# A change to a kernel

A Trainium2 kernel in Tile for eight cores. Each change is traced through the code before it is run; then its result is given, and at the end why.

## The inputs

From the reference program:

~~~python
kernel_name = 'mk_cond_seq_d2_seqx_r4_2e5cb8'
~~~

The reference program's inputs, by name, type and shape, before any split over the cores:

~~~text
x: bfloat16 [2, 1024, 256]
cond_2048: bfloat16 [2, 512]
mask_BxS_ff1: bfloat16 [2, 1024]
mask_BxSx1_fk1: bfloat16 [2, 1024, 1]
L0_cond_norm_w: bfloat16 [256]
L0_cond_norm_b: bfloat16 [256]
L0_cond_q_w: bfloat16 [256, 256]
L0_cond_q_b: bfloat16 [256]
L0_cond_k_w: bfloat16 [256, 256]
L0_cond_k_b: bfloat16 [256]
L0_cond_v_w: bfloat16 [256, 256]
L0_cond_v_b: bfloat16 [256]
L0_cond_emb_w: bfloat16 [512, 512]
L0_cond_emb_b: bfloat16 [512]
L0_cond_sb_norm_w: bfloat16 [256]
L0_cond_sb_norm_b: bfloat16 [256]
L0_cond_out_w: bfloat16 [256, 256]
L0_cond_out_b: bfloat16 [256]
L1_cond_ln_w: bfloat16 [256]
L1_cond_ln_b: bfloat16 [256]
L1_cond_Wq: bfloat16 [256, 256]
L1_cond_bq: bfloat16 [256]
L1_cond_Wk: bfloat16 [256, 256]
L1_cond_bk: bfloat16 [256]
L1_cond_Wv: bfloat16 [256, 256]
L1_cond_bv: bfloat16 [256]
L1_cond_W_emb: bfloat16 [512, 512]
L1_cond_b_emb: bfloat16 [512]
L1_cond_ln2_w: bfloat16 [256]
L1_cond_ln2_b: bfloat16 [256]
L1_cond_W_out: bfloat16 [256, 256]
L1_cond_b_out: bfloat16 [256]
~~~

## The kernel

This version passes the check below.

~~~python
import ml_dtypes
import numpy as np
from concourse import bass, mybir
from concourse.kernels.custom_comms.operand import DstId, remote_transfer
from concourse.libnrt import PhysicalAddress, get_dma_mask_from_physical, logical_to_physical_core_id
AF = mybir.ActivationFunctionType
OP = mybir.AluOpType
AX = mybir.AxisListType
ET = mybir.EngineType
F32 = mybir.dt.float32
I32 = mybir.dt.int32
BF = mybir.dt.bfloat16
EPS = 1e-5
SHIFT = 24.0
GROUPS = [list(range(8))]
def input_shard_spec():
    return {
        "x": ("core_a", None, None),
        "cond_2048": ("core_a", None),
        "mask_BxS_ff1": ("core_a", None),
        "mask_BxSx1_fk1": ("core_a", None, None),
    }
def chip_of(arm):
    rank = arm.logical % 8
    phys = lambda r: logical_to_physical_core_id(arm.logical - rank + r, arm.node_id_4, trn_type="TRN2")
    assert phys(rank) == int(arm) % 128 and all(phys(r) // 8 == phys(rank) // 8 for r in range(8))
    return rank, phys(rank), phys
def run(*gens):
    res = [None] * len(gens)
    live = list(range(len(gens)))
    while live:
        for i in list(live):
            try:
                next(gens[i])
            except StopIteration as e:
                res[i] = e.value
                live.remove(i)
    return res
def stagger(first, second, extras):
    order = [(0, 3), (1, 2), (0, 1), (1, 1), (0, 1), (1, 1), (0, 1), (1, 1), (0, 1), (1, 1), (2, 1), (0, 1), (1, 1), (2, 1), (0, 1), (1, 1), (0, 1), (1, 1), (0, 1), (1, 1), (0, 3), (1, 3)]
    gens = [first, second]
    for i, n in order:
        for _ in range(n):
            extras.pop(0)() if i == 2 else next(gens[i])
    return run(first, second)
def kernel(tc, ins, outs):
    nc = tc.nc
    x, out = ins["x"], outs[0]
    pid_sp = nc.sync.partition_id()
    ctab = np.zeros((128, 134), np.float32)
    ctab[:, 0:128] = np.eye(128)
    for p in range(128):
        ctab[p, 128 + (p // 16) % 2] = 1.0
        ctab[p, 130 + p // 32] = 1.0
    const_dram = nc.inline_tensor(ctab.astype(ml_dtypes.bfloat16), name="ctab")
    with (
        tc.sbuf_pool(name="w", bufs=1) as wp,
        tc.sbuf_pool(name="a", bufs=2) as ap,
        tc.psum_pool(name="pss", bufs=2) as pss,
        tc.psum_pool(name="psa", bufs=2) as psa,
        tc.psum_pool(name="psm", bufs=2) as psm,
        tc.manual_schedule(engines={ET.PE, ET.Activation, ET.DVE, ET.SP, ET.Pool}),
    ):
        def bank(name, dt=F32):
            return psm.tile([128, 512] if dt == F32 else [128, 1024], dt, name=name, tag="m")
        def abank(name, dt=F32):
            return psa.tile([128, 512] if dt == F32 else [128, 1024], dt, name=name, tag="acc")
        def sbank(name, dt=F32):
            return pss.tile([128, 1024] if dt == F32 else [128, 2048], dt, name=name, tag="s")
        wq = wp.tile([128, 2, 256], BF, name="wq")
        wk = wp.tile([128, 2, 256], BF, name="wk")
        wv = wp.tile([128, 2, 256], BF, name="wv")
        ct = wp.tile([128, 134], BF, name="ct")
        pcv = lambda w: w.rearrange("(c p) n -> p c n", p=128)
        nc.gpsimd.dma_start(out=wq[:], in_=pcv(ins["L0_cond_q_w"][:, :]))
        nc.gpsimd.dma_start(out=wk[:], in_=pcv(ins["L0_cond_k_w"][:, :]))
        nc.gpsimd.dma_start(out=wv[:], in_=pcv(ins["L0_cond_v_w"][:, :]))
        ident, par, ind = ct[:, 0:128], ct[:, 128:130], ct[:, 130:134]
        xq = [wp.tile([128, 2, 256], BF, name=f"xq{i}") for i in range(4)]
        def xload(i):
            nc.sync.dma_start(out=xq[i][:], in_=x[0, bass.ds(((pid_sp + i) & 3) * 256, 256), :].rearrange("(t p) d -> p t d", p=128))
        xload(0)
        rows1 = wp.tile([6, 128], BF, name="rows1")
        nc.scalar.dma_start(out=ct[:], in_=const_dram[:, :])
        for i, k in enumerate(["L0_cond_norm_w", "L0_cond_norm_b", "L0_cond_q_b"]):
            nc.scalar.dma_start(out=rows1[2 * i:2 * i + 2, :], in_=ins[k][:].rearrange("(c p) -> c p", p=128))
        rowsm = wp.tile([8, 128], BF, name="rowsm")
        for i in range(4):
            o = ((pid_sp + i) & 3) * 256
            nc.sync.dma_start(out=rowsm[2 * i:2 * i + 2, :], in_=ins["mask_BxS_ff1"][0, bass.ds(o, 256)].rearrange("(t p) -> t p", p=128))
        xload(1)
        def brow(name):
            t = wp.tile([128, 256], BF, name="b_" + name)
            nc.sync.dma_start(out=t[:], in_=ins[name][:].partition_broadcast(128))
            return t
        vb = brow("L0_cond_v_b")
        xload(2)
        xload(3)
        rows2 = wp.tile([26, 128], BF, name="rows2")
        r = 0
        rix = {}
        for k, ap_ in [("cond", ins["cond_2048"][0])] + [(k, ins[k][:]) for k in [
                "L0_cond_emb_b", "L0_cond_sb_norm_w", "L0_cond_sb_norm_b",
                "L1_cond_ln_w", "L1_cond_ln_b", "L1_cond_bq", "L1_cond_b_emb", "L1_cond_ln2_w", "L1_cond_ln2_b"]]:
            n = ap_.shape[0] // 128
            nc.sync.dma_start(out=rows2[r:r + n, :], in_=ap_.rearrange("(c p) -> c p", p=128))
            rix[k] = r
            r += n
        m1row = wp.tile([2, 128], BF, name="m1row")
        nc.sync.dma_start(out=m1row[:], in_=ins["mask_BxSx1_fk1"][0, bass.ds((pid_sp & 3) * 256, 256), 0].rearrange("(t p) -> t p", p=128))
        def wload(name, nk):
            t = wp.tile([128, nk, ins[name].shape[1]], BF, name="w_" + name)
            nc.sync.dma_start(out=t[:], in_=pcv(ins[name][:, :]))
            return t
        we0 = wload("L0_cond_emb_w", 4)
        wo0 = wload("L0_cond_out_w", 2)
        ob0 = brow("L0_cond_out_b")
        we1 = wload("L1_cond_W_emb", 4)
        wk1 = wload("L1_cond_Wk", 2)
        wv1 = wload("L1_cond_Wv", 2)
        wq1 = wload("L1_cond_Wq", 2)
        bv1 = brow("L1_cond_bv")
        wo1 = wload("L1_cond_W_out", 2)
        bo1 = brow("L1_cond_b_out")
        zt = wp.tile([128, 512], BF, name="zt")
        nc.vector.memset(zt[:], 0.0)
        act0 = wp.tile([1, 1], F32, name="act0")
        nc.vector.memset(act0[:], 0.0)
        nc.scalar.activation(act0[:], act0[:], AF.Exp)
        vt = wp.tile([128, 8, 16, 17], BF, name="vt")
        v1 = wp.tile([128, 2, 8, 33], BF, name="v1")
        nc.gpsimd.memset(v1[:, :, :, 32:33], 1.0)
        def g_rstd(src, name):
            s6 = ap.tile([128, 6], F32, name="s6_" + name, tag="s6", bufs=4)
            mv = ap.tile([128, 2], F32, name="mv_" + name, tag="mv", bufs=8)
            ve = ap.tile([128, 1], F32, name="ve_" + name, tag="ve", bufs=4)
            hv = ap.tile([128, 1], F32, name="hv_" + name, tag="hv", bufs=4)
            yi = ap.tile([128, 1], I32, name="yi_" + name, tag="yi", bufs=4)
            nc.vector.bn_stats(s6[:], src)
            yield
            nc.vector.bn_aggr(mv[:], s6[:])
            yield
            nc.vector.tensor_scalar(ve[:], mv[:, 1:2], EPS, None, OP.add)
            yield
            nc.vector.tensor_scalar(hv[:], mv[:, 1:2], EPS, -0.5, OP.add, OP.mult)
            nc.vector.tensor_scalar(yi[:], ve[:].bitcast(I32), -0.5, float(0x5F3759DF), OP.mult, OP.add)
            yield
            y = yi[:].bitcast(F32)
            for it in range(2):
                a = ap.tile([128, 1], F32, name=f"na{it}_" + name, tag="na", bufs=4)
                y2 = ap.tile([128, 1], F32, name=f"ny{it}_" + name, tag=f"ny{it}", bufs=8)
                nc.vector.scalar_tensor_tensor(a[:], y, hv[:], y, OP.mult, OP.mult)
                yield
                nc.vector.scalar_tensor_tensor(y2[:], a[:], 1.5, y, OP.add, OP.mult)
                yield
                y = y2[:]
            return mv[:, 0:1], y
        def g_norm(src, name):
            mean, rs = yield from g_rstd(src, name)
            xh = ap.tile([128, 256], BF, name="xh_" + name, tag="xh", bufs=6)
            nc.vector.tensor_scalar(xh[:], src, mean, rs, OP.subtract, OP.mult)
            yield
            return xh
        def g_bn(srcs, name):
            T = len(srcs)
            mv = wp.tile([128, T, 2], F32, name="mvb_" + name)
            s6s = []
            for t in range(T):
                s6 = ap.tile([128, 6], F32, name=f"s6b_{name}{t}", tag="s6b", bufs=4)
                nc.vector.bn_stats(s6[:], srcs[t])
                s6s.append(s6)
                yield
            for t in range(T):
                nc.vector.bn_aggr(mv[:, t, :], s6s[t][:])
                yield
            return mv
        def pool_rstd(mv, T, name):
            sm = lambda n, dt=F32: wp.tile([128, T], dt, name=f"{n}_{name}")
            ve, hv, yi, a, nm = sm("bve"), sm("bhv"), sm("byi", I32), sm("ba"), sm("bnm")
            g = nc.gpsimd
            g.tensor_scalar(ve[:], mv[:, :, 1], EPS, None, OP.add)
            g.tensor_scalar(hv[:], mv[:, :, 1], EPS, -0.5, OP.add, OP.mult)
            g.tensor_scalar(yi[:], ve[:].bitcast(I32), -0.5, float(0x5F3759DF), OP.mult, OP.add)
            y = yi[:].bitcast(F32)
            for it in range(2):
                y2 = sm(f"by{it}")
                g.tensor_tensor(a[:], y, y, OP.mult)
                g.tensor_tensor(a[:], a[:], hv[:], OP.mult)
                g.tensor_scalar(a[:], a[:], 1.5, None, OP.add)
                g.tensor_tensor(y2[:], a[:], y, OP.mult)
                y = y2[:]
            return y
        def warm(n, name, cols=512):
            w = sbank("warm" + name)
            for _ in range(n):
                nc.tensor.matmul(w[:, 0:cols], lhsT=zt[:, 0:128], rhs=zt[:, 0:cols], start=True, stop=True)
        nw = lambda c: c1[:, c:c + 1]
        nb = lambda c: c1[:, 2 + c:3 + c]
        qb = lambda c: c1[:, 4 + c:5 + c]
        qp = wp.tile([128, 2, 2, 8, 128], BF, name="qp")
        nc.vector.memset(qp[:, 0], 0.0)
        nc.gpsimd.memset(qp[:, 1], 0.0)
        kT = wp.tile([128, 2, 8, 128], BF, name="kT")
        parb = par.unsqueeze(2).to_broadcast([128, 2, 128])
        warm(6, "0")
        c1 = wp.tile([128, 6], F32, name="c1")
        pt = bank("pt_r1", BF)
        nc.tensor.transpose(pt[:, 0:6], rows1[:], ident[0:6, 0:6])
        warm(5, "1")
        mcol = wp.tile([128, 8], F32, name="mcol")
        kw = wp.tile([128, 8], F32, name="kw")
        vbm = wp.tile([128, 8, 256], BF, name="vbm")
        xTo = [[wp.tile([128, 128], BF, name=f"xTo{t}{c}") for c in range(2)] for t in range(2)]
        def v_evac(m, pv):
            nc.vector.scalar_tensor_tensor(vt[:, m, :, 0:16], pv.rearrange("p (h d) -> p h d", h=16), mcol[:, m:m + 1], vbm[:, m, :].rearrange("p (h d) -> p h d", h=16), OP.mult, OP.add)
        def own_tp(t, xh, alloc, act):
            tp = [alloc(f"tpo{t}{c}", BF) for c in range(2)]
            for c in range(2):
                nc.tensor.transpose(tp[c][:, 0:128], xh[:, c * 128:c * 128 + 128], ident)
            if act:
                nc.scalar.activation(xTo[t][0][:], tp[0][:, 0:128], AF.Identity, bias=nb(0), scale=nw(0))
            else:
                nc.vector.tensor_scalar(xTo[t][0][:], tp[0][:, 0:128], nw(0), nb(0), OP.mult, OP.add)
            nc.scalar.activation(xTo[t][1][:], tp[1][:, 0:128], AF.Identity, bias=nb(1), scale=nw(1))
        def own_mm(t, c, w, p):
            for k in range(2):
                nc.tensor.matmul(p[:, 0:128], lhsT=w[:, k, c * 128:c * 128 + 128], rhs=xTo[t][k][:], start=k == 0, stop=k == 1)
        def own_qmm(t, c, alloc):
            pq = alloc(f"pqo{t}{c}")
            own_mm(t, c, wq, pq)
            return pq
        def own_qev(t, c, pq, split):
            q2 = ap.tile([128, 2, 128], BF, name=f"q2{t}{c}", tag="q2")
            nc.vector.scalar_tensor_tensor(q2[:], pq[:, 0:128].unsqueeze(1).to_broadcast([128, 2, 128]), qb(c), parb, OP.add, OP.mult)
            for i in range(4):
                o, s_ = qp[32 * i:32 * i + 32, t, c, 2 * i:2 * i + 2, :], q2[32 * i:32 * i + 32]
                if split[i] == "a":
                    nc.scalar.activation(o, s_, AF.Copy)
                else:
                    nc.vector.tensor_copy(o, s_)
        def own_q(t, c, alloc, split):
            own_qev(t, c, own_qmm(t, c, alloc), split)
        def own_vmm(t):
            pv = bank(f"pvo{t}")
            for k in range(2):
                nc.tensor.matmul(pv[:, 0:256], lhsT=xTo[t][k][:], rhs=wv[:, k, :], start=k == 0, stop=k == 1)
            return pv
        def own_vev(t, pv):
            v_evac(t, pv[:, 0:256])
        def g_c1():
            for _ in range(3):
                yield
            nc.vector.tensor_copy(c1[:], pt[:, 0:6])
        def masks():
            pm = abank("pt_m", BF)
            nc.tensor.transpose(pm[:, 0:8], rowsm[:], ident[0:8, 0:8])
            nc.vector.tensor_copy(mcol[:], pm[:, 0:8])
            nc.vector.tensor_scalar(kw[:], mcol[:], -1.0, 1.0e6, OP.add, OP.mult)
            nc.scalar.activation(kw[:], kw[:], AF.Exp)
        def masks2():
            nc.vector.tensor_tensor(mcol[:], mcol[:], kw[:], OP.mult)
            nc.gpsimd.tensor_copy(vt[:, :, :, 16], kw[:].unsqueeze(2).to_broadcast([128, 8, 16]))
            for m in range(2):
                nc.gpsimd.tensor_scalar(vbm[:, m, :], vb[:], mcol[:, m:m + 1], 0.0, OP.mult, OP.add)
        seq = [(p, t) for p, t in [(0, 0), (0, 1), (1, 0), (1, 1), (2, 0), (3, 0), (2, 1), (3, 1)]]
        units = [(t, 2 * p + ml, c) for p, t in seq for ml in range(2) for c in range(2)]
        NU = len(units)
        stile = {}
        acc = [None, None]
        seen = [0, 0]
        def emit_s(k):
            t, m, c = units[k]
            s = sbank(f"s{k}").rearrange("p (j a n) -> p j a n", j=2, a=4)
            stile[k] = s
            for j in range(2):
                r = slice(64 * j, 64 * j + 64)
                nc.tensor.matmul(s[:, j], lhsT=kT[r, c, m, :], rhs=qp[r, t, c, 4 * j:4 * j + 4, :], start=True, stop=True)
        def emit_exp(k):
            s = stile.pop(k)
            pe = ap.tile([128, 8, 128], BF, name=f"p{k}", tag="pe", bufs=4)
            nc.scalar.activation(pe[:].rearrange("p a n -> p (a n)"), s.rearrange("p a b n -> p (a b n)"), AF.Exp, bias=-SHIFT)
            return pe
        def emit_pv(k, pe):
            t, m, c = units[k]
            if acc[t] is None:
                acc[t] = abank(f"acc{t}")
            seen[t] += 1
            for j in range(8):
                h = 8 * c + j
                nc.tensor.matmul(acc[t][:, 17 * h:17 * h + 17], lhsT=pe[:, j, :], rhs=vt[:, m, h, :], start=seen[t] == 1 and j == 0, stop=seen[t] >= 15, skip_group_check=True)
        def xh_of(p, mv, rs, o):
            xhs = []
            for t in range(2):
                xh = ap.tile([128, 256], BF, name=f"xh_p{p}{t}", tag="xh", bufs=6)
                nc.vector.tensor_scalar(xh[:], xq[p][:, t, :], mv[:, o + t, 0:1], rs[:, o + t:o + t + 1], OP.subtract, OP.mult)
                xhs.append(xh)
            return xhs
        def vbm_of(p):
            for t in range(2):
                nc.gpsimd.tensor_scalar(vbm[:, 2 * p + t, :], vb[:], mcol[:, 2 * p + t:2 * p + t + 1], 0.0, OP.mult, OP.add)
        def g_other(p):
            gb = g_bn([xq[p][:, t, :] for t in range(2)], f"p{p}")
            next(gb)
            next(gb)
            yield
            mv = run(gb)[0]
            rs = pool_rstd(mv, 2, f"p{p}")
            yield
            vbm_of(p)
            xhs = xh_of(p, mv, rs, 0)
            yield
            yield from g_pair(p, xhs)
        def g_pair(p, xhs):
            tp = bank(f"tp{p}", BF)
            v = tp[:, 0:512].rearrange("p (c t n) -> p c t n", c=2, t=2)
            for c in range(2):
                for t in range(2):
                    nc.tensor.transpose(v[:, c, t, :], xhs[t][:, c * 128:c * 128 + 128], ident)
            xt = ap.tile([128, 2, 256], BF, name=f"xt{p}", tag="xt")
            for c in range(2):
                nc.vector.tensor_scalar(xt[:, c, :], v[:, c].rearrange("p t n -> p (t n)"), nw(c), nb(c), OP.mult, OP.add)
            yield
            for c in range(2):
                pk = bank(f"pk{p}{c}")
                for k in range(2):
                    nc.tensor.matmul(pk[:, 0:256], lhsT=wk[:, k, c * 128:c * 128 + 128], rhs=xt[:, k, :], start=k == 0, stop=k == 1)
                nc.vector.tensor_copy(kT[:, c, 2 * p:2 * p + 2, :].rearrange("p t n -> p (t n)"), pk[:, 0:256])
                yield
            for t in range(2):
                pv = bank(f"pv{p}{t}")
                for k in range(2):
                    nc.tensor.matmul(pv[:, 0:256], lhsT=xt[:, k, t * 128:t * 128 + 128], rhs=wv[:, k, :], start=k == 0, stop=k == 1)
                v_evac(2 * p + t, pv[:, 0:256])
                yield
        xh0, xh1, _ = run(g_norm(xq[0][:, 0, :], "o0"), g_norm(xq[0][:, 1, :], "o1"), g_c1())
        own_tp(0, xh0, bank, False)
        gst = g_bn([xq[1][:, t, :] for t in range(2)], "p1")
        masks()
        next(gst)
        next(gst)
        warm(1, "2")
        pk = sbank("pko00")
        own_mm(0, 0, wk, pk)
        nc.scalar.activation(kT[:, 0, 0, :], pk[:, 0:128], AF.Copy)
        own_q(0, 0, sbank, "vvva")
        own_tp(1, xh1, abank, True)
        pk = bank("pko01")
        own_mm(0, 1, wk, pk)
        nc.scalar.activation(kT[:, 1, 0, :], pk[:, 0:128], AF.Copy)
        masks2()
        own_q(0, 1, bank, "vvvv")
        mv1 = run(gst)[0]
        rs1 = pool_rstd(mv1, 2, "p1")
        emit_s(0)
        for c in range(2):
            pk = abank(f"pko1{c}")
            own_mm(1, c, wk, pk)
            nc.vector.tensor_copy(kT[:, c, 1, :], pk[:, 0:128])
        pv0 = own_vmm(0)
        pq10 = own_qmm(1, 0, bank)
        emit_s(1)
        own_vev(0, pv0)
        own_qev(1, 0, pq10, "vvvv")
        pq11 = own_qmm(1, 1, abank)
        vbm_of(1)
        xhp1 = [None]
        c2 = wp.tile([128, 28], F32, name="c2")
        c2c = lambda k, c: c2[:, rix[k] + c:rix[k] + c + 1]
        m1c = c2[:, 26:28]
        sc = wp.tile([128, 4], BF, name="sc")
        kmb = wp.tile([128, 2], F32, name="kmb")
        m1k = wp.tile([128, 2], F32, name="m1k")
        k1w = wp.tile([128, 2], F32, name="k1w")
        vbm1 = wp.tile([128, 2, 256], BF, name="vbm1")
        r0 = wp.tile([128, 2, 256], F32, name="r0")
        halves = [wp.tile([128, 4], F32, name=f"hf{i}") for i in range(2)]
        def g_cond():
            pt = bank("pt_r2", BF)
            nc.tensor.transpose(pt[:, 0:26], rows2[:], ident[0:26, 0:26])
            nc.tensor.transpose(pt[:, 26:28], m1row[:], ident[0:2, 0:2])
            nc.vector.tensor_copy(c2[:], pt[:, 0:28])
            yield
            ctn = wp.tile([128, 4], F32, name="ctn")
            cc0 = c2[:, rix["cond"]:rix["cond"] + 4]
            nc.scalar.activation(ctn[:], cc0, AF.Tanh, scale=0.5)
            nc.vector.scalar_tensor_tensor(ctn[:], ctn[:], 1.0, cc0, OP.add, OP.mult)
            nc.vector.tensor_scalar(sc[:], ctn[:], 0.5, None, OP.mult)
            nc.vector.tensor_scalar(kmb[:], m1c, -1.0, 1.0e6, OP.add, OP.mult)
            for t in range(2):
                nc.gpsimd.tensor_tensor(r0[:, t, :], xq[0][:, t, :], ob0[:], OP.add)
            yield
            for li, (we, kb, kw_, kb2) in enumerate([(we0, "L0_cond_emb_b", "L0_cond_sb_norm_w", "L0_cond_sb_norm_b"), (we1, "L1_cond_b_emb", "L1_cond_ln2_w", "L1_cond_ln2_b")]):
                pe_ = bank("pe_" + kb)
                for j in range(4):
                    for k in range(4):
                        nc.tensor.matmul(pe_[:, j:j + 1], lhsT=we[:, k, j * 128:j * 128 + 128], rhs=sc[:, k:k + 1], start=k == 0, stop=k == 3)
                    if j < 3:
                        yield
                e = wp.tile([128, 4], F32, name="e_" + kb)
                f = 1.0 if li else 0.5
                nc.vector.tensor_tensor(e[:], pe_[:, 0:4], c2[:, rix[kb]:rix[kb] + 4], OP.add)
                if not li:
                    nc.vector.tensor_scalar(e[:], e[:], 0.5, None, OP.mult)
                g = wp.tile([128, 2], F32, name="g_" + kb)
                nc.vector.tensor_scalar(g[:], e[:, 0:2], f, None, OP.add)
                hf = halves[li]
                nc.vector.tensor_tensor(hf[:, 0:2], g[:], c2[:, rix[kw_]:rix[kw_] + 2], OP.mult)
                nc.vector.tensor_tensor(hf[:, 2:4], g[:], c2[:, rix[kb2]:rix[kb2] + 2], OP.mult)
                nc.vector.tensor_tensor(hf[:, 2:4], hf[:, 2:4], e[:, 2:4], OP.add)
                yield
        allg = [wp.tile([128, 8, 256], BF, name=f"allg{t}") for t in range(2)]
        r01 = wp.tile([128, 2, 256], F32, name="r01")
        mean256 = wp.tile([128, 128], BF, name="mean256")
        nc.gpsimd.memset(mean256[:], 1.0 / 256)
        lnbb = wp.tile([128, 2, 128], BF, name="lnbb")
        wsc = {w: wp.tile([128, 2, 256], BF, name=f"wsc{w}") for w in "kv"}
        wfc = {w: wp.tile([128, 2, 256], BF, name=f"wfc{w}") for w in "kv"}
        bvf = wp.tile([128, 256], F32, name="bvf")
        def g_fold():
            for w, src in (("k", wk1), ("v", wv1)):
                for c in range(2):
                    nc.gpsimd.tensor_scalar(wsc[w][:, c, :], src[:, c, :], c2c("L1_cond_ln_w", c), 0.0, OP.mult, OP.add)
            for c in range(2):
                nc.gpsimd.tensor_copy(lnbb[:, c, :], c2c("L1_cond_ln_b", c).to_broadcast([128, 128]))
            yield
            for w in "kv":
                pc = bank("pc_" + w)
                for c in range(2):
                    nc.tensor.matmul(pc[:, 0:256], lhsT=mean256[:], rhs=wsc[w][:, c, :], start=c == 0, stop=c == 1)
                nc.vector.tensor_tensor(wfc[w][:], wsc[w][:], pc[:, 0:256].unsqueeze(1).to_broadcast([128, 2, 256]), OP.subtract)
                yield
            pb = bank("pb_v")
            for c in range(2):
                nc.tensor.matmul(pb[:, 0:256], lhsT=lnbb[:, c, :], rhs=wv1[:, c, :], start=c == 0, stop=c == 1)
            nc.vector.tensor_tensor(bvf[:], pb[:, 0:256], bv1[:], OP.add)
            yield
            for t in range(2):
                nc.gpsimd.tensor_scalar(vbm1[:, t, :], bvf[:], m1c[:, t:t + 1], 0.0, OP.mult, OP.add)
            for t in range(2):
                nc.gpsimd.tensor_tensor(r01[:, t, :], r0[:, t, :], bo1[:], OP.add)
            for t in range(2):
                nc.gpsimd.memset(allg[t][:], 0.0)
            yield
        def g_tail(yv, rz, H, half, resid, wo, name, dt_out, hidden=False, silu=False):
            dh = 256 // H
            yn = ap.tile([128, 256], F32, name="yn_" + name, tag="yn")
            nc.vector.tensor_tensor(yn[:].rearrange("p (h d) -> p h d", h=H), yv, rz.unsqueeze(2).to_broadcast([128, H, dh]), OP.mult)
            yield
            xh = yield from g_norm(yn[:], name)
            if hidden:
                tp = bank("tp_" + name, BF)
                v = [tp[:, 128 * c:128 * c + 128] for c in range(2)]
            else:
                v = [sbank(f"tp{c}_" + name, BF)[:, 0:128] for c in range(2)]
            hs = ap.tile([128, 2, 128], BF, name="hs_" + name, tag="hs")
            for c in range(2):
                nc.tensor.transpose(v[c], xh[:, c * 128:c * 128 + 128], ident)
            yield
            if silu:
                for c in range(2):
                    nc.scalar.activation(hs[:, c], v[c], AF.Silu, bias=half[:, 2 + c:3 + c], scale=half[:, c:c + 1])
            elif hidden:
                th = ap.tile([128, 2, 128], F32, name="th_" + name, tag="th")
                u = ap.tile([128, 2, 128], F32, name="u_" + name, tag="u")
                for c in range(2):
                    nc.vector.tensor_scalar(u[:, c], v[c], half[:, c:c + 1], half[:, 2 + c:3 + c], OP.mult, OP.add)
                nc.scalar.activation(th[:], u[:], AF.Tanh)
                nc.vector.scalar_tensor_tensor(hs[:], th[:], 1.0, u[:], OP.add, OP.mult)
            else:
                th = ap.tile([128, 2, 128], F32, name="th_" + name, tag="th")
                u = ap.tile([128, 2, 128], F32, name="u_" + name, tag="u")
                nc.vector.tensor_scalar(u[:, 1], v[1], half[:, 1:2], half[:, 3:4], OP.mult, OP.add)
                nc.scalar.activation(th[:, 0], v[0], AF.Tanh, bias=half[:, 2:3], scale=half[:, 0:1])
                nc.scalar.activation(th[:, 1], v[1], AF.Tanh, bias=half[:, 3:4], scale=half[:, 1:2])
                nc.vector.tensor_scalar(u[:, 0], v[0], half[:, 0:1], half[:, 2:3], OP.mult, OP.add)
                for c in range(2):
                    nc.vector.scalar_tensor_tensor(hs[:, c], th[:, c], 1.0, u[:, c], OP.add, OP.mult)
            yield
            po = bank("po_" + name)
            for k in range(2):
                nc.tensor.matmul(po[:, 0:256], lhsT=hs[:, k, :], rhs=wo[:, k, :], start=k == 0, stop=k == 1)
            xo = ap.tile([128, 256], dt_out, name="xo_" + name, tag="xo_" + name)
            nc.vector.tensor_tensor(xo[:], po[:, 0:256], resid, OP.add)
            yield
            return xo, po
        rall = wp.tile([128, 50], F32, name="rall")
        def g_tail0(t, hidden):
            a = acc[t][:, 0:272].rearrange("p (h e) -> p h e", e=17)
            rz = rall[:, 16 * t:16 * t + 16]
            nc.vector.reciprocal(rz, a[:, :, 16])
            yield
            return (yield from g_tail(a[:, :, 0:16], rz, 16, halves[0], r0[:, t, :], wo0, f"t0{t}", BF, hidden))
        eqT = wp.tile([128, 2, 2, 128], BF, name="eqT")
        ek = wp.tile([128, 2, 256], BF, name="ek")
        r1 = wp.tile([128, 2, 256], F32, name="r1")
        rzq = rall[:, 32:48].rearrange("p (t h) -> p t h", t=2)
        attp = [None]
        x1 = [None, None]
        def g_front(t):
            name = f"f{t}"
            x1b, po = x1[t]
            xt = ap.tile([128, 2, 128], BF, name="xr_" + name, tag="xr")
            if t == 0:
                tp = bank("tp_" + name, BF)
                for c in range(2):
                    nc.tensor.transpose(tp[:, 128 * c:128 * c + 128], x1b[:, c * 128:c * 128 + 128], ident)
                nc.vector.tensor_copy(xt[:].rearrange("p c n -> p (c n)"), tp[:, 0:256])
                yield
                nc.vector.tensor_tensor(r1[:, t, :], po[:, 0:256], r01[:, t, :], OP.add)
            else:
                tp = [sbank(f"tp{c}_" + name, BF) for c in range(2)]
                for c in range(2):
                    nc.tensor.transpose(tp[c][:, 0:128], x1b[:, c * 128:c * 128 + 128], ident)
                for c in range(2):
                    nc.scalar.activation(xt[:, c, :], tp[c][:, 0:128], AF.Copy)
                yield
            pk = bank("pk1_" + name)
            pv = (sbank if t else bank)("pv1_" + name)
            for w, p in (("k", pk), ("v", pv)):
                for k in range(2):
                    nc.tensor.matmul(p[:, 0:256], lhsT=xt[:, k, :], rhs=wfc[w][:, k, :], start=k == 0, stop=k == 1)
            yield
            mean, rs = yield from g_rstd(x1b[:], name)
            nc.scalar.activation(ek[:, t, :], pk[:, 0:256], AF.Exp, bias=kmb[:, t:t + 1], scale=rs)
            rsm = ap.tile([128, 1], F32, name="rsm_" + name, tag="rsm")
            nc.vector.tensor_tensor(rsm[:], rs, m1c[:, t:t + 1], OP.mult)
            yield
            nc.vector.scalar_tensor_tensor(v1[:, t, :, 0:32], pv[:, 0:256].rearrange("p (h d) -> p h d", h=8), rsm[:], vbm1[:, t, :].rearrange("p (h d) -> p h d", h=8), OP.mult, OP.add)
            yield
            if attp[0] is None:
                attp[0] = abank("attp")
            for h in range(8):
                c, i = h // 4, h % 4
                nc.tensor.matmul(attp[0][32 * i:32 * i + 32, c * 33:c * 33 + 33], lhsT=ek[:, t, 32 * h:32 * h + 32], rhs=v1[:, t, h, :], start=t == 0 and c == 0, stop=t == 1, skip_group_check=True)
            yield
            return mean, rs
        def g_q1(t, mean, rs):
            x1b, po = x1[t]
            xh = ap.tile([128, 256], BF, name=f"xh_q{t}", tag="xh", bufs=6)
            nc.vector.tensor_scalar(xh[:], x1b[:], mean, rs, OP.subtract, OP.mult)
            if t:
                nc.vector.tensor_tensor(r1[:, t, :], po[:, 0:256], r01[:, t, :], OP.add)
            yield
            tp = [sbank(f"tq{c}_{t}", BF) for c in range(2)]
            xt = ap.tile([128, 2, 128], BF, name=f"xtq{t}", tag="xtq")
            for c in range(2):
                nc.tensor.transpose(tp[c][:, 0:128], xh[:, c * 128:c * 128 + 128], ident)
            nc.vector.tensor_scalar(xt[:, 0], tp[0][:, 0:128], c2c("L1_cond_ln_w", 0), c2c("L1_cond_ln_b", 0), OP.mult, OP.add)
            nc.scalar.activation(xt[:, 1], tp[1][:, 0:128], AF.Identity, bias=c2c("L1_cond_ln_b", 1), scale=c2c("L1_cond_ln_w", 1))
            yield
            for c in range(2):
                pq = bank(f"pq1_{t}{c}")
                for k in range(2):
                    nc.tensor.matmul(pq[:, 0:128], lhsT=wq1[:, k, c * 128:c * 128 + 128], rhs=xt[:, k, :], start=k == 0, stop=k == 1)
                nc.scalar.activation(eqT[:, c, t, :], pq[:, 0:128], AF.Exp, bias=c2c("L1_cond_bq", c))
            yield
            pz = sbank(f"pz{t}")
            for c in range(2):
                nc.tensor.matmul(pz[:, 4 * c:4 * c + 4], lhsT=eqT[:, c, t, :], rhs=ind, start=True, stop=True)
            nc.vector.reciprocal(rzq[:, t, :], pz[:, 0:8])
            yield
        def g_a():
            x1[0] = yield from g_tail0(0, True)
            return (yield from g_front(0))
        plan = {}
        def put(k0, g, n):
            for i in range(n):
                plan.setdefault(k0 + i, []).append(g)
        g1, g2, g3, gc, gw = g_pair(1, xhp1), g_other(2), g_other(3), g_cond(), g_fold()
        order = [(2, gc), (3, g1), (4, g1), (4, g2), (4, gc), (5, g1), (5, g2), (6, g1), (6, g3), (7, g1), (7, g3)]
        order += [(8, gc), (8, gc), (9, g2), (9, gc), (9, gc)]
        order += [(10, g2), (11, g2), (12, g2), (13, g2), (13, g3), (14, g2), (15, g3), (16, g3), (17, g3), (18, g3), (19, g3)]
        order += [(17, gw), (20, gw), (21, gw), (22, gw), (23, gw), (23, gc), (24, gc), (25, gc), (28, gc)]
        for k, g in order:
            put(k, g, 1)
        def fill(t):
            for o, n in ((272, 240), (272, 64)):
                nc.tensor.matmul(acc[t][:, o:o + n], lhsT=zt[:, 0:128], rhs=zt[:, 0:n], start=False, stop=False, skip_group_check=True)
        def step(g, n=1):
            for _ in range(n):
                next(g)
        ga = None
        for k in range(NU):
            pe = emit_exp(k)
            if k + 2 < NU:
                emit_s(k + 2)
            emit_pv(k, pe)
            if k < 23:
                for g in plan.get(k, []):
                    next(g, None)
            if k == 0:
                pv1 = own_vmm(1)
                own_vev(1, pv1)
                own_qev(1, 1, pq11, "vvvv")
                xhp1[:] = xh_of(1, mv1, rs1, 0)
            if k == 23:
                ga = g_a()
            if k >= 23:
                step(ga, {23: 3, 24: 4, 25: 4, 26: 1, 29: 2, 30: 1, 31: 3}.get(k, 0))
                for g in plan.get(k, []):
                    next(g, None)
            if k in (0, 1, 8, 9, 10) or 23 <= k < 32:
                fill(1 if k > 10 else 0)
        def g_b():
            x1[1] = yield from g_tail0(1, False)
            return (yield from g_front(1))
        gb = g_b()
        for who, n in ((ga, 2), (gb, 1), (ga, 2), (gb, 1), (ga, 1), (gb, 1), (ga, 1), (gb, 1), (ga, 1), (gb, 8), (ga, 1), (gb, 1), (ga, 1), (gb, 1)):
            step(who, n)
        st1 = run(gb, ga)
        att = wp.tile([128, 66], F32, name="att")
        nc.vector.tensor_copy(att[:], attp[0][:, 0:66])
        every = wp.tile([128, 4, 66], F32, name="every")
        with tc.collective(replica_groups=GROUPS, shared_outs=[every[:]], sems=1, alternate_barrier_sems=True) as cc:
            for arm in tc.SwitchCoreId([ET.Pool], n=256):
                rank, src, phys = chip_of(arm)
                taken, transfers = 0, []
                for r in range(rank & 4, (rank & 4) + 4):
                    free = get_dma_mask_from_physical(src, phys(r)) & ~taken
                    mask = sum(1 << e for e in [e for e in range(16) if free >> e & 1][:4])
                    taken |= mask
                    to = PhysicalAddress.from_phys(phys(r))
                    transfers.append(remote_transfer(dst_ids=[DstId(rid=to.rid, pnc=to.pnc)], dma_engine_mask=mask, remote_sem=cc.sems[0].sem, src=att[:], dst=every[:, rank & 3, :]))
                cc.remote_dma_fused(transfers)
            cc.wait_inc(cc.sems[0], 16, acquire=[every[:]])
        run(g_q1(0, *st1[1]), g_q1(1, *st1[0]))
        nc.scalar.activation(act0[:], act0[:], AF.Silu)
        asum = wp.tile([128, 2, 33], F32, name="asum")
        zs = wp.tile([128, 2], F32, name="zs")
        nc.vector.tensor_reduce(zs[:], every[:].rearrange("p s (c e) -> p c e s", c=2)[:, :, 32, :], axis=AX.X, op=OP.add)
        nc.vector.tensor_reduce(asum[:].rearrange("p a b -> p (a b)"), every[:].rearrange("p s f -> p f s"), axis=AX.X, op=OP.add)
        rk = rall[:, 48:50]
        nc.vector.reciprocal(rk, zs[:])
        abd = wp.tile([128, 2, 128], BF, name="abd")
        indb = ind.unsqueeze(2).to_broadcast([128, 4, 32])
        def make_abd(asum, rk):
            for c in range(2):
                nc.vector.scalar_tensor_tensor(abd[:, c, :].rearrange("p (i l) -> p i l", i=4), asum[:, c, 0:32].unsqueeze(1).to_broadcast([128, 4, 32]), rk[:, c:c + 1], indb, OP.mult, OP.mult)
        make_abd(asum, rk)
        fl = wp.tile([1, 1], F32, name="fl")
        fall = wp.tile([1, 8, 1], F32, name="fall")
        fint = wp.tile([1, 1], I32, name="fint")
        onec = wp.tile([128, 1], BF, name="onec")
        nc.gpsimd.memset(onec[:], 1.0)
        cl = wp.tile([128, 50], F32, name="cl")
        ok = wp.tile([128, 50], F32, name="ok")
        nc.gpsimd.tensor_scalar(cl[:], rall[:], 1e-30, 1e20, OP.max, OP.min)
        def flag0():
            nc.vector.tensor_tensor(ok[:], cl[:], rall[:], OP.is_equal)
        def flag():
            okm = wp.tile([128, 1], BF, name="okm")
            nc.vector.tensor_reduce(okm[:], ok[:], axis=AX.X, op=OP.min)
            pf = bank("pf")
            nc.tensor.matmul(pf[0:1, 0:1], lhsT=okm[:], rhs=onec[:], start=True, stop=True)
            nc.scalar.activation(fl[:], pf[0:1, 0:1], AF.Copy)
            with tc.collective(replica_groups=GROUPS, shared_outs=[fall[:]], sems=1) as cc:
                inc = cc.remote_dma_broadcast_einops(fall[:], fl[:], remote_sem=cc.sems[0], repeat="R p f -> S p R f")
                cc.wait_inc(cc.sems[0], inc, acquire=[fall[:]])
        of = out.rearrange("b s d -> (b s) d").rearrange("(r t p) d -> t p r d", t=2, p=128)
        def g_out(t, pre="t"):
            py = abank(f"py{pre}{t}")
            for c in range(2):
                nc.tensor.matmul(py[:, c * 128:c * 128 + 128], lhsT=eqT[:, c, t, :], rhs=abd[:, c, :], start=True, stop=True)
            yield
            xo = yield from g_tail(py[:, 0:256].rearrange("p (h d) -> p h d", h=8), rzq[:, t, :], 8, halves[1], r1[:, t, :], wo1, f"{pre}1{t}", BF, silu=True)
            return xo[0]
        def slow():
            pv_ = nc.vector.partition_id()
            pl = pv_ & 4
            onesr = wp.tile([1, 128], BF, name="onesr")
            nc.vector.memset(onesr[:], 1.0)
            mrow = wp.tile([128, 4, 256], BF, name="s_mrow")
            for i in range(4):
                nc.sync.dma_start(out=mrow[:, i, :], in_=ins["mask_BxS_ff1"][0, bass.ds(((pid_sp + i) & 3) * 256, 256)].partition_broadcast(128))
            m1b = wp.tile([128, 256], BF, name="s_m1b")
            nc.sync.dma_start(out=m1b[:], in_=ins["mask_BxSx1_fk1"][0, bass.ds((pid_sp & 3) * 256, 256), 0].partition_broadcast(128))
            bqb = brow("L1_cond_bq")
            mb = wp.tile([128, 1024], F32, name="s_mb")
            nc.vector.tensor_scalar(mb[:], mrow[:].rearrange("p a b -> p (a b)"), -1.0, 1.0e6, OP.add, OP.mult)
            mb1 = wp.tile([128, 256], F32, name="s_mb1")
            nc.vector.tensor_scalar(mb1[:], m1b[:], -1.0, 1.0e6, OP.add, OP.mult)
            kk = wp.tile([128, 2, 256], F32, name="s_kk")
            x1s = []
            for t in range(2):
                nc.gpsimd.tensor_scalar(vbm1[:, t, :], bv1[:], m1c[:, t:t + 1], 0.0, OP.mult, OP.add)
            for t in range(2):
                sacc = abank(f"s_acc{t}")
                z = ap.tile([128, 16], F32, name=f"s_z{t}", tag="s_z")
                for h in range(16):
                    c, j = h // 8, (h % 8) // 4
                    r = slice(64 * j, 64 * j + 64)
                    ps = sbank(f"s_s{t}{h}")
                    for g in range(2):
                        nc.tensor.matmul(ps[:, 512 * g:512 * g + 512], lhsT=qp[r, t, c, h % 8, :], rhs=kT[r, c, 4 * g:4 * g + 4, :], start=True, stop=True)
                    sm = ap.tile([128, 1024], F32, name=f"s_m{t}{h}", tag="s_m")
                    nc.vector.tensor_tensor(sm[:], ps[:], mb[:], OP.add)
                    mx = ap.tile([128, 1], F32, name=f"s_x{t}{h}", tag="s_x")
                    nc.vector.tensor_reduce(mx[:], sm[:], axis=AX.X, op=OP.max)
                    nc.vector.tensor_scalar(mx[:], mx[:], -1.0, None, OP.mult)
                    pe = ap.tile([128, 1024], BF, name=f"s_p{t}{h}", tag="s_p")
                    nc.scalar.activation(pe[:], sm[:], AF.Exp, bias=mx[:], accum_out=z[:, h:h + 1])
                    pt_ = bank(f"s_t{t}{h}", BF)
                    for m in range(8):
                        nc.tensor.transpose(pt_[:, 128 * m:128 * m + 128], pe[:, 128 * m:128 * m + 128], ident)
                    pT = ap.tile([128, 8, 128], BF, name=f"s_pT{t}{h}", tag="s_pT")
                    nc.vector.tensor_copy(pT[:].rearrange("p m n -> p (m n)"), pt_[:])
                    for m in range(8):
                        nc.tensor.matmul(sacc[:, 16 * h:16 * h + 16], lhsT=pT[:, m, :], rhs=vt[:, m, h, 0:16], start=h == 0 and m == 0, stop=m == 7, skip_group_check=True)
                rz = ap.tile([128, 16], F32, name=f"s_rz{t}", tag="s_rz")
                nc.vector.reciprocal(rz[:], z[:])
                x1s.append(run(g_tail(sacc[:, 0:256].rearrange("p (h e) -> p h e", e=16), rz[:], 16, halves[0], r0[:, t, :], wo0, f"s0{t}", F32, True))[0][0])
                xh = run(g_norm(x1s[t][:], f"s_f{t}"))[0]
                xt = [ap.tile([128, 128], BF, name=f"s_xt{t}{c}", tag=f"s_xt{c}") for c in range(2)]
                for c in range(2):
                    tp = bank(f"s_tp{t}{c}", BF)
                    nc.tensor.transpose(tp[:, 0:128], xh[:, c * 128:c * 128 + 128], ident)
                    nc.vector.tensor_scalar(xt[c][:], tp[:, 0:128], c2c("L1_cond_ln_w", c), c2c("L1_cond_ln_b", c), OP.mult, OP.add)
                for c in range(2):
                    pk = bank(f"s_pk{t}{c}")
                    for k in range(2):
                        nc.tensor.matmul(pk[:, 0:128], lhsT=wk1[:, k, c * 128:c * 128 + 128], rhs=xt[k][:], start=k == 0, stop=k == 1)
                    nc.vector.tensor_tensor(kk[:, c, 128 * t:128 * t + 128], pk[:, 0:128], mb1[:, 128 * t:128 * t + 128], OP.add)
                pv = bank(f"s_pv{t}")
                for k in range(2):
                    nc.tensor.matmul(pv[:, 0:256], lhsT=xt[k][:], rhs=wv1[:, k, :], start=k == 0, stop=k == 1)
                nc.vector.scalar_tensor_tensor(v1[:, t, :, 0:32], pv[:, 0:256].rearrange("p (h d) -> p h d", h=8), m1c[:, t:t + 1], vbm1[:, t, :].rearrange("p (h d) -> p h d", h=8), OP.mult, OP.add)
                pq = bank(f"s_pq{t}")
                for k in range(2):
                    nc.tensor.matmul(pq[:, 0:256], lhsT=xt[k][:], rhs=wq1[:, k, :], start=k == 0, stop=k == 1)
                q = ap.tile([128, 8, 32], F32, name=f"s_q{t}", tag="s_q")
                nc.vector.tensor_tensor(q[:].rearrange("p h d -> p (h d)"), pq[:, 0:256], bqb[:], OP.add)
                qm = ap.tile([128, 8], F32, name=f"s_qm{t}", tag="s_qm")
                nc.vector.tensor_reduce(qm[:], q[:], axis=AX.X, op=OP.max)
                nc.vector.tensor_tensor(q[:], q[:], qm[:].unsqueeze(2).to_broadcast([128, 8, 32]), OP.subtract)
                eq = ap.tile([128, 256], BF, name=f"s_eq{t}", tag="s_eq")
                nc.scalar.activation(eq[:], q[:].rearrange("p h d -> p (h d)"), AF.Exp)
                nc.vector.tensor_reduce(qm[:], eq[:].rearrange("p (h d) -> p h d", h=8), axis=AX.X, op=OP.add)
                nc.vector.reciprocal(rzq[:, t, :], qm[:])
                for c in range(2):
                    tp = bank(f"s_tq{t}{c}", BF)
                    nc.tensor.transpose(tp[:, 0:128], eq[:, c * 128:c * 128 + 128], ident)
                    nc.vector.tensor_copy(eqT[:, c, t, :], tp[:, 0:128])
                nc.gpsimd.tensor_tensor(r1[:, t, :], x1s[t][:], bo1[:], OP.add)
            def exchange(dst, src):
                with tc.collective(replica_groups=GROUPS, shared_outs=[dst[:]], sems=1) as cc:
                    inc = cc.remote_dma_broadcast_einops(dst[:], src[:], remote_sem=cc.sems[0], repeat="R p f -> S p R f")
                    cc.wait_inc(cc.sems[0], inc, acquire=[dst[:]])
            km = wp.tile([128, 2], F32, name="s_km")
            nc.vector.tensor_reduce(km[:], kk[:], axis=AX.X, op=OP.max)
            kma = wp.tile([128, 8, 2], F32, name="s_kma")
            exchange(kma, km)
            kmx = wp.tile([128, 2], F32, name="s_kmx")
            nc.vector.tensor_reduce(kmx[:], kma[:, bass.ds(pl, 4), :].rearrange("p s f -> p f s"), axis=AX.X, op=OP.max)
            nc.vector.tensor_scalar(kmx[:], kmx[:], -1.0, None, OP.mult)
            ekT = wp.tile([128, 2, 256], BF, name="s_ekT")
            for c in range(2):
                nc.scalar.activation(ekT[:, c, :], kk[:, c, :], AF.Exp, bias=kmx[:, c:c + 1])
            sat = abank("s_at")
            for t in range(2):
                tp = bank(f"s_tk{t}", BF)
                for c in range(2):
                    nc.tensor.transpose(tp[:, 128 * c:128 * c + 128], ekT[:, c, 128 * t:128 * t + 128], ident)
                nc.vector.tensor_copy(ek[:, t, :], tp[:, 0:256])
                for h in range(8):
                    c, i = h // 4, h % 4
                    nc.tensor.matmul(sat[32 * i:32 * i + 32, c * 33:c * 33 + 33], lhsT=ek[:, t, 32 * h:32 * h + 32], rhs=v1[:, t, h, :], start=t == 0 and c == 0, stop=t == 1, skip_group_check=True)
            sats = wp.tile([128, 66], F32, name="s_ats")
            nc.vector.tensor_copy(sats[:], sat[:, 0:66])
            sata = wp.tile([128, 8, 66], F32, name="s_ata")
            exchange(sata, sats)
            ss = wp.tile([128, 2, 33], F32, name="s_ss")
            nc.vector.tensor_reduce(ss[:].rearrange("p a b -> p (a b)"), sata[:, bass.ds(pl, 4), :].rearrange("p s f -> p f s"), axis=AX.X, op=OP.add)
            srk = wp.tile([128, 2], F32, name="s_rk")
            nc.vector.reciprocal(srk[:], ss[:, :, 32])
            make_abd(ss, srk)
            sx = run(g_out(0, "s"), g_out(1, "s"))
            sg = [wp.tile([128, 8, 256], BF, name=f"s_g{t}") for t in range(2)]
            for t in range(2):
                exchange(sg[t], sx[t])
                nc.sync.dma_start(out=of[t], in_=sg[t][:])
        xos = stagger(g_out(0), g_out(1), [flag0, flag])
        with tc.collective(replica_groups=GROUPS, shared_outs=[a_[:] for a_ in allg], sems=2, alternate_barrier_sems=True) as cc:
            for arm in tc.SwitchCoreId([ET.Pool], n=256):
                rank, src, phys = chip_of(arm)
                legal = get_dma_mask_from_physical(src, phys(0))
                eng = [e for e in range(16) if legal >> e & 1][-8:]
                to = PhysicalAddress.from_phys(phys(0))
                for t in range(2):
                    cc.remote_dma(allg[t][:, rank, :], xos[t][:], remote_sem=cc.sems[t], pid=to.pnc, routing_id=to.rid, dma_engine_mask=sum(1 << e for e in eng))
                if rank == 0:
                    for t in range(2):
                        cc.wait_inc(cc.sems[t], 8 * 8, acquire=[allg[t][:]])
        for t in range(2):
            (nc.sync if t else nc.scalar).dma_start(out=of[t], in_=allg[t][:])
        ftot = wp.tile([1, 1], F32, name="ftot")
        nc.vector.tensor_reduce(ftot[:], fall[:].rearrange("p r f -> p (r f)"), axis=AX.X, op=OP.add)
        nc.vector.tensor_scalar(fint[:], ftot[:], 1023.5, None, OP.is_lt)
        bad = nc.values_load(fint[:], min_val=0, max_val=1)
        with tc.If(bad > 0):
            slow()
~~~

## The check

Each version is built for the chip and then run in the instruction-level simulator with its race detector on. The run must end, and the outputs must be finite and agree with the reference within bounds. A version can fail by a data race, a semaphore race, a deadlock, NaN or inf, wrong values, a read of memory that it has not written, or a refusal by the build. The simulator fills memory that was never written with NaN and refuses most reads of bytes that still belong to an earlier tile. Tile gives a tile its slot at its first write; tiles of one tag take their slots in the order in which the code first writes them, while other ready work may be reordered; a deadlock over slots is found when the kernel is built. The race detector takes semaphore waits and drains, with what follows from them, as order. Queue order serves between TensorE's matmuls and transposes, except in the row-tile case below; on another engine it does not order a compute instruction's write after an earlier compute instruction's read, whatever the distance. It also counts as data races, when nothing orders them, two engines on one PSUM bank and 32-partition quadrant, reads included; two matmuls from different row tiles of one tiling mode into one bank and quadrant; and two Pool instructions in which different Q7 cores both read or both write the same 16 partitions, the cores being counted from each operand's start partition. A wait on an engine's compute instruction covers its earlier compute instructions. Most reads of SBUF or PSUM bytes last written under another tensor's name are refused, padding included.

## Change 1, to the kernel above

~~~diff
--- before.py
+++ after.py
@@ -36,12 +36,13 @@
                 res[i] = e.value
                 live.remove(i)
     return res
-def stagger(first, second, extras):
-    order = [(0, 3), (1, 2), (0, 1), (1, 1), (0, 1), (1, 1), (0, 1), (1, 1), (0, 1), (1, 1), (2, 1), (0, 1), (1, 1), (2, 1), (0, 1), (1, 1), (0, 1), (1, 1), (0, 1), (1, 1), (0, 3), (1, 3)]
+def stagger(first, second, extras, warm):
+    order = [(0, 3), (1, 2), (3, 1), (0, 1), (1, 1), (0, 1), (1, 1), (0, 1), (1, 1), (0, 1), (1, 1), (2, 1), (0, 1), (1, 1), (2, 1), (0, 1), (1, 1), (0, 1), (1, 1)]
+    order += [(0, 1), (1, 2), (0, 2), (1, 1), (0, 1), (1, 2)]
     gens = [first, second]
     for i, n in order:
         for _ in range(n):
-            extras.pop(0)() if i == 2 else next(gens[i])
+            extras.pop(0)() if i == 2 else warm() if i == 3 else next(gens[i])
     return run(first, second)
 def kernel(tc, ins, outs):
     nc = tc.nc
@@ -527,8 +528,6 @@
             yield
             nc.vector.scalar_tensor_tensor(v1[:, t, :, 0:32], pv[:, 0:256].rearrange("p (h d) -> p h d", h=8), rsm[:], vbm1[:, t, :].rearrange("p (h d) -> p h d", h=8), OP.mult, OP.add)
             yield
-            if attp[0] is None:
-                attp[0] = abank("attp")
             for h in range(8):
                 c, i = h // 4, h % 4
                 nc.tensor.matmul(attp[0][32 * i:32 * i + 32, c * 33:c * 33 + 33], lhsT=ek[:, t, 32 * h:32 * h + 32], rhs=v1[:, t, h, :], start=t == 0 and c == 0, stop=t == 1, skip_group_check=True)
@@ -570,7 +569,7 @@
         order = [(2, gc), (3, g1), (4, g1), (4, g2), (4, gc), (5, g1), (5, g2), (6, g1), (6, g3), (7, g1), (7, g3)]
         order += [(8, gc), (8, gc), (9, g2), (9, gc), (9, gc)]
         order += [(10, g2), (11, g2), (12, g2), (13, g2), (13, g3), (14, g2), (15, g3), (16, g3), (17, g3), (18, g3), (19, g3)]
-        order += [(17, gw), (20, gw), (21, gw), (22, gw), (23, gw), (23, gc), (24, gc), (25, gc), (28, gc)]
+        order += [(17, gw), (20, gw), (21, gw), (22, gw), (23, gw), (23, gc), (24, gc), (25, gc), (29, gc)]
         for k, g in order:
             put(k, g, 1)
         def fill(t):
@@ -596,7 +595,7 @@
             if k == 23:
                 ga = g_a()
             if k >= 23:
-                step(ga, {23: 3, 24: 4, 25: 4, 26: 1, 29: 2, 30: 1, 31: 3}.get(k, 0))
+                step(ga, {23: 3, 24: 4, 25: 4, 26: 1, 29: 2, 30: 2, 31: 5}.get(k, 0))
                 for g in plan.get(k, []):
                     next(g, None)
             if k in (0, 1, 8, 9, 10) or 23 <= k < 32:
@@ -604,9 +603,18 @@
         def g_b():
             x1[1] = yield from g_tail0(1, False)
             return (yield from g_front(1))
+        def pfill(tile, n):
+            for _ in range(n):
+                nc.tensor.matmul(tile[:, 256:512], lhsT=zt[:, 0:128], rhs=zt[:, 0:256], start=False, stop=False, skip_group_check=True)
+        attp[0] = abank("attp")
         gb = g_b()
-        for who, n in ((ga, 2), (gb, 1), (ga, 2), (gb, 1), (ga, 1), (gb, 1), (ga, 1), (gb, 1), (ga, 1), (gb, 8), (ga, 1), (gb, 1), (ga, 1), (gb, 1)):
-            step(who, n)
+        for w in "a1 b1 a1 b1 a1 b1 a1 b1 f12 b7 a1 b1 f4 b1 a1 f4 b1 b4 f2 b8 f6 b1".split():
+            n = int(w[1:])
+            if w[0] == "f":
+                pfill(attp[0], n)
+            else:
+                for _ in range(n):
+                    next(ga if w[0] == "a" else gb, None)
         st1 = run(gb, ga)
         att = wp.tile([128, 66], F32, name="att")
         nc.vector.tensor_copy(att[:], attp[0][:, 0:66])
@@ -657,12 +665,13 @@
                 inc = cc.remote_dma_broadcast_einops(fall[:], fl[:], remote_sem=cc.sems[0], repeat="R p f -> S p R f")
                 cc.wait_inc(cc.sems[0], inc, acquire=[fall[:]])
         of = out.rearrange("b s d -> (b s) d").rearrange("(r t p) d -> t p r d", t=2, p=128)
+        py = [None, None]
         def g_out(t, pre="t"):
-            py = abank(f"py{pre}{t}")
-            for c in range(2):
-                nc.tensor.matmul(py[:, c * 128:c * 128 + 128], lhsT=eqT[:, c, t, :], rhs=abd[:, c, :], start=True, stop=True)
-            yield
-            xo = yield from g_tail(py[:, 0:256].rearrange("p (h d) -> p h d", h=8), rzq[:, t, :], 8, halves[1], r1[:, t, :], wo1, f"{pre}1{t}", BF, silu=True)
+            py[t] = abank(f"py{pre}{t}")
+            for c in range(2):
+                nc.tensor.matmul(py[t][:, c * 128:c * 128 + 128], lhsT=eqT[:, c, t, :], rhs=abd[:, c, :], start=True, stop=True)
+            yield
+            xo = yield from g_tail(py[t][:, 0:256].rearrange("p (h d) -> p h d", h=8), rzq[:, t, :], 8, halves[1], r1[:, t, :], wo1, f"{pre}1{t}", BF, silu=True)
             return xo[0]
         def slow():
             pv_ = nc.vector.partition_id()
@@ -778,7 +787,7 @@
             for t in range(2):
                 exchange(sg[t], sx[t])
                 nc.sync.dma_start(out=of[t], in_=sg[t][:])
-        xos = stagger(g_out(0), g_out(1), [flag0, flag])
+        xos = stagger(g_out(0), g_out(1), [flag0, flag], lambda: pfill(py[1], 16))
         with tc.collective(replica_groups=GROUPS, shared_outs=[a_[:] for a_ in allg], sems=2, alternate_barrier_sems=True) as cc:
             for arm in tc.SwitchCoreId([ET.Pool], n=256):
                 rank, src, phys = chip_of(arm)
~~~

### Trace

1. The diff, in order.
 - `stagger` takes `warm`, puts `(3, 1)` after `(1, 2)` and rewrites the last entries of its order.
 - `g_front` no longer creates `attp` (tag `acc`, two slots).
 - The last `gc` step moves from k=28 to k=29 (tag `m`).
 - `ga` steps become 2 at k=30 and 5 at k=31.
 - `pfill(tile, n)` is new: matmuls into columns 256:512 with `start=False`. `attp[0] = abank("attp")` now precedes `gb`.
 - A string of steps with f12, f4, f4, f2, f6 replaces the old tuple list.
 - `py` becomes an outer list, and `pfill(py[1], 16)` is the warm call.

2. Does `ga` reach the shared accumulation before `gb`? Counting yields: reciprocal 1, yn 2, rstd 3 to 10, xh 11, transposes 12, hs 13, po/xo 14, front copy 15, pk/pv 16, rstd 17 to 24, ek 25, v1 26, attp matmuls 27, return 28. In the loop, 3+4+4+1 gives 12, k=29 gives 14, k=30 gives 16, k=31 gives 21. The string adds four a1, so 25, then f12. Two more a1 give 26 and 27. `gb` counts 4, 11, 12, 13 before a27, then 14, 18, 26, 27. So t=0 with `start=True` at c=0 precedes t=1. Neither generator is exhausted before `run(gb, ga)`, so both return values survive `next(..., None)`. The order holds.

3. Does moving `gc` starve tag `m`? The ten `gc` steps open the second `pe_` bank at k=23 and read it at k=29, after that trip's `ga` steps. Live at k=26: `pe_` in one slot, `tp_t00` in the other. At k=29, step 13 reads `tp_t00` through both `u` writes, so `po_t00` takes its slot in step 14. Then `gc` reads `pe_`, freeing the first slot. At k=30, step 15 gives `tp_f0` that slot, and its copy frees it. Step 16 reads `po` into `r1` before creating `pk1_f0` and `pv1_f0`, so both slots are available. They are held to steps 25 and 26. `gb` step 14 needs `po_t01`, and it comes after a27. Step 16 of `gb` takes `pk1_f1` beside it, while `pv1_f1` is on tag `s`. No slot cycle appears.

4. Are `halves` ready? `halves[0]` is written at the sixth `gc` step, k=9, and read at `ga` step 13, k=29. `halves[1]` is written at k=29 and first read in `g_out`. The writers precede the readers.

5. `stagger` counts. Generator 0: 3, plus seven single steps gives 10, then 1, 2, 1 gives 14. Generator 1: 2 plus seven gives 9, then 2, 1, 2 gives 14. `g_out` yields 14 times and returns on the fifteenth call, so no bare `StopIteration` escapes. Tag `s`: generator 0 runs steps 12 and 13 together, releasing its two transposes before generator 1's step 12. The two extras are popped once each. This closes.

6. `pfill(py[1], 16)`. By then generator 1 has run steps 1 and 2: the two `start=True` matmuls and the `yn` read of columns 0:256. Is there a PE against DVE bank collision? Both touch one tensor's bank, and Tile serializes same-bank pairs of different engines within a tensor. Which bits are set in 256:512? As the Trainium skill's PSUM page states, a `first_mm` matmul clears the whole 2 KiB bank's bits over the quadrants written, here all four. The first warm matmul therefore overwrites, and the later 15 add zeros onto `py[1]`'s own bytes. It is clean.

7. `pfill(attp[0], 12)` after the fourth b1. What does the first of these meet? It is now the first write of `attp`, so it takes a slot at that point. The two latest earlier tiles of tag `acc` are `acc0` and `acc1`. `acc0` was last read by `yn` in `ga` step 2, and `acc1` was last read in `gb` step 2. Whichever slot is taken, it last held an `acc` tile. The matmul is `start=False` on columns 256:512, with all 128 output partitions.

8. Written bits in that slot. `emit_pv` clears the bank once, at `seen[t] == 1 and j == 0`, then writes `17 * h` up to 272. Head 15 covers 255:272, so bits 256:272 are set on all quadrants. `fill(0)` at k=0, 1, 8, 9, 10 writes 272:512 of `acc0`; `fill(1)` at k=23 to 31 does so for `acc1`. So every bit in 256:512 is set in either slot. No `start=True` on `attp` has run: the first is in `ga` step 27, after f12 and the first f4.

9. Does `start=False` read? The PSUM page says a matmul without `first_mm` adds where the bit is set, and that tensors aliasing a bank share the bits. The first of the 12 thus forms old value + 0 from bytes last written under `acc0` or `acc1`. Could the zero operand make this harmless? For the values, yes: nobody reads `attp` columns 256:512, `att` copies 0:66, and step 27 clears the bits. But the check refuses a read of bytes last written under another tensor's name, and an accumulate consumes the old contents. `fill(t)` never met this, because `acc[t]` had been started first. In the former kernel, the first write of `attp` was the `start=True` matmul.

10. The later fills. After a27, each of the four quadrants had a `start=True` at h=0..3, so bits in 256:512 are clear. The next f4 overwrites and the rest add onto `attp`'s own bytes. Columns 0:66 are untouched, and t=1 accumulates on t=0's set bits. The fills use all 128 rows and the attp matmuls contract over 128 partitions, so no different row tiles meet.

11. Weighing. Slot order, yield counts, the moved `gc` and the `py` fills close. What remains is the first `attp` fill accumulating onto the previous `acc` tile, on any schedule, because both candidate slots have the bits set. The doubt is whether the simulator counts an accumulating matmul as a read of those bytes; if it does not, the values come out right. The forecast is a refusal as a stale-tile read.

Verdict before the run: it reads memory that it has not written, or goes out of bounds (chance of passing: 34 in 100).

### Result

The version read memory that it had not written, or went out of bounds.

~~~text
concourse.bass_interp.WorkerFailure: Worker process crashed during simulation: 1 (exit code 1), 2 (exit code 1), 3 (exit code 1), 4 (exit code 1), 5 (exit code 1), 6 (exit code 1), 7 (exit code 1), 8 (exit code 1)
Worker 1 raised RuntimeError: Attempt to read data for psum tensor attp_1114 (id: 80) accessed memory that's potentially conflicting with
- acc0_384 (line 68, id: 22)
(The other workers' errors are in this exception's `raised`, and on stderr.)
~~~

## Trying a fix

Steps 7 to 9 found it: `attp_1114` (id 80) is read where the bytes are still `acc0_384`'s (line 68, id 22). The first matmul of f12 must overwrite and own columns 256:512; later fills must keep `start=False`, or they would clear t=0's bits before t=1 accumulates.

~~~diff
--- before.py
+++ after.py
@@ -604,7 +604,7 @@
             x1[1] = yield from g_tail0(1, False)
             return (yield from g_front(1))
-        def pfill(tile, n):
-            for _ in range(n):
-                nc.tensor.matmul(tile[:, 256:512], lhsT=zt[:, 0:128], rhs=zt[:, 0:256], start=False, stop=False, skip_group_check=True)
+        def pfill(tile, n, fresh=False):
+            for i in range(n):
+                nc.tensor.matmul(tile[:, 256:512], lhsT=zt[:, 0:128], rhs=zt[:, 0:256], start=fresh and i == 0, stop=fresh and i == 0, skip_group_check=True)
         attp[0] = abank("attp")
         gb = g_b()
@@ -612,5 +612,5 @@
             n = int(w[1:])
             if w[0] == "f":
-                pfill(attp[0], n)
+                pfill(attp[0], n, n == 12)
             else:
                 for _ in range(n):
~~~

The one f12 call precedes every other access of `attp`. Its first matmul overwrites columns 256:512, so the other 11 and the first f4 add to `attp`'s own zeros. Step 27 of `ga` restarts all four quadrants, and no fill clears bits after it. `py[1]` is already started before its fills. The remaining risk is a second fault in the reordered slots or the later fills, which the crash hid; the counts recounted so far show none. Chance of passing: 88 in 100.

The patched version passed the check.

The run confirms that the patched version passes in the simulator; it was not run on a chip. The patch cures the fault and gives up no fill, overlap or order. Its `stop` expression was not tested alone. The cause says "later fills must keep `start=False`", but the first f4 also precedes step 27 of `ga`; only the fills after that step would clear t=0's bits.

## Why change 1 failed

The Trainium skill's PSUM page gives the rule: a matmul without `first_mm` adds where the written bit is set, and the bits belong to physical PSUM, so a new tile inherits them. Before the change, the first write of `attp` was its own `start=True` matmul, and `fill(t)` met only a started accumulator.

On a chip (not run) the unpatched fills add zero to columns nobody reads, since `att` copies 0:66, and the later starts of all four quadrants clear the bits. Only the checker objects.

The trace in hindsight. The forecast was right. Steps 7 to 9 decided it, and they hold. The result settles the doubt in step 11: the simulator does treat such an accumulate as a read. The run of the patched version showed no second fault.

To carry over. When a filler matmul with `start=False` becomes the first write of a PSUM tile in a reused slot, check which written bits the slot's former tile left set in those columns; where any is set, give that first matmul `start=True`.
